# A change to a kernel

A Trainium2 kernel in raw Bass. Each change is traced through the code before it is run; then its result is given, and at the end why.

## The inputs

The reference program's inputs, by name, type and shape:

~~~text
x: float32 [6250, 256]
src: int32 [100000]
dst: int32 [100000]
edge_attr_256: float32 [100000, 256]
edge_attr_64: float32 [100000, 64]
edge_weight: float32 [100000]
L0_gnn_W: float32 [256, 256]
L0_gnn_att_src: float32 [4, 64]
L0_gnn_att_dst: float32 [4, 64]
L0_gnn_bias: float32 [256]
L0_gnn_prelu_a: float32 [1]
L1_gnn_W1: float32 [256, 256]
L1_gnn_b1: float32 [256]
L1_gnn_W2: float32 [256, 256]
L1_gnn_b2: float32 [256]
L1_gnn_gamma: float32 [256]
L1_gnn_beta: float32 [256]
L2_gnn_W: float32 [256, 256]
L2_gnn_b: float32 [256]
L3_gnn_Wq: float32 [256, 256]
L3_gnn_bq: float32 [256]
L3_gnn_Wk: float32 [256, 256]
L3_gnn_bk: float32 [256]
L3_gnn_Wv: float32 [256, 256]
L3_gnn_bv: float32 [256]
L3_gnn_We: float32 [64, 32]
L3_gnn_be: float32 [32]
L3_gnn_Wo: float32 [256, 256]
L3_gnn_bo: float32 [256]
L3_gnn_ln1_g: float32 [256]
L3_gnn_ln1_b: float32 [256]
L3_gnn_ln2_g: float32 [256]
L3_gnn_ln2_b: float32 [256]
L3_gnn_W1: float32 [256, 1024]
L3_gnn_b1: float32 [1024]
L3_gnn_W2: float32 [1024, 256]
L3_gnn_b2: float32 [256]
L3_gnn_alpha: float32 [1]
L3_gnn_beta: float32 [1]
~~~

## The kernel

This version passes the check below. Parts that the changes do not touch are left out, as marked.

~~~python
import numpy as np
from contextlib import ExitStack, contextmanager
import concourse.bass as bass
from concourse import mybir
F32 = mybir.dt.float32
I32 = mybir.dt.int32
BF16 = mybir.dt.bfloat16
ALU = mybir.AluOpType
ACT = mybir.ActivationFunctionType
AX = mybir.AxisListType
P = 128
N = 6250
E = 100000
D = 256
# ... lines 15 to 21 left out
STEPS = -(-(EDGE_TILES + NODE_TILES - 1) // (GROUP * RING)) * GROUP * RING
# ... lines 23 to 31 left out
BIG = 1.0e30
# ... lines 33 to 36 left out
    def sem(name):
        held.append(nc.alloc_semaphore(name=name))
        return held[-1]
# ... lines 40 to 44 left out
    def __init__(self, eng, sem, base=0):
        self.eng, self.sem, self.base, self.n = eng, sem, base, 0
    def tick(self, ins):
        ins.then_inc(self.sem, 1)
        self.n += 1
        return ins
# ... lines 51 to 95 left out
    def sb(name, shape, dt=F32):
        return ctx.enter_context(nc.sbuf_tensor(name, shape, dt))
    def dram(name, shape, dt=F32):
        return nc.dram_tensor(name, shape, dt, kind="Internal").ap()
    k.lane = sb("lane", [P, 1])
    k.iota = sb("iota", [P, P])
    k.ident = sb("ident", [P, P])
# ... lines 103 to 112 left out
    k.psum = ctx.enter_context(nc.psum_tensor("psum", [P, 8, 512], F32))
# ... lines 114 to 152 left out
def transpose_pair(pe, psum_bank, rows, ident, halves=2):
# ... lines 154 to 158 left out
def prepare(nc, k, src, dst, weight, gcn_bias, x, w, att_src, att_dst, bias):
    with ExitStack() as ctx:
        def sb(name, shape, dt=F32):
            return ctx.enter_context(nc.sbuf_tensor(name, shape, dt))
        sem = ctx.enter_context(semaphores(nc))
# ... lines 164 to 195 left out
        link = sb("p_link", [1, 4, STEPS])
# ... lines 197 to 251 left out
        def _(pool):
# ... lines 253 to 265 left out
            pool.dma_start(k.rows_link.rearrange("(o a) s -> o a s", o=1), link[:]).then_inc(tables_stored, 16)
# ... lines 267 to 275 left out
        def _(act):
            act.dma_start(bias_row[:], gcn_bias.partition_broadcast(P)).then_inc(bias_landed, 16)
            act.wait_ge(bias_landed, 16)
            for half in k.gcn[1].rearrange("(h t p) d -> h p t d", h=2, p=P):
                act.dma_start(half, bias_row[:].unsqueeze(1).to_broadcast([P, NT // 2, D])).then_inc(table_out, 16)
            act.wait_ge(zeroed, 1)
            for table in k.gcn[2:]:
                for half in table.rearrange("(h t p) d -> h p t d", h=2, p=P):
                    act.dma_start(half, zero[:].unsqueeze(1).to_broadcast([P, NT // 2, D])).then_inc(table_out, 16)
# ... lines 285 to 293 left out
        def _(dve):
# ... lines 295 to 323 left out
            ch.tick(dve.tensor_scalar(k.anti[:], k.iota[:], k.lane[:, 0:1], float(P - 1), ALU.add, ALU.is_equal))
# ... lines 325 to 336 left out
            ch.then(dve.tensor_tensor(last[:], ps[0:NODE_TILES, 0, 0:1], k.lane[0:NODE_TILES, :], ALU.add))
# ... lines 338 to 362 left out
            ch.tick(dve.tensor_scalar(k.first_gap[:], k.dloc[:], 0.0, -BIG, ALU.is_lt, ALU.mult))
            ch.then(dve.tensor_scalar(k.last_gap[:], k.dloc[:], float(P - 1), -BIG, ALU.is_gt, ALU.mult))
# ... lines 365 to 387 left out
            ch.tick(dve.tensor_scalar(flat(mask[:]), flat(dlocbuf[:]), 0.0, -BIG, ALU.is_lt, ALU.mult))
            ch.then(dve.tensor_scalar(flat(above[:]), flat(dlocbuf[:]), float(P - 1), -BIG, ALU.is_gt, ALU.mult))
# ... lines 390 to 393 left out
            ch.then(dve.tensor_scalar(stop[:, :, 1:P], stop[:, :, 1:P], -BIG, None, ALU.mult))
            dve.sem_inc(stop_ready, 1)
            ch.wait()
            ch.tick(dve.tensor_scalar(k.first_gap[:], k.first_gap[:], -BIG, None, ALU.mult))
            ch.tick(dve.tensor_scalar(k.last_gap[:], k.last_gap[:], -BIG, None, ALU.mult))
            ch.then(dve.tensor_tensor(joint[:, 1:STEPS], ends[:, 0, 1:STEPS], ends[:, 1, 0:STEPS - 1], ALU.not_equal))
            ch.then(dve.tensor_scalar(joint[:, 1:STEPS], joint[:, 1:STEPS], -BIG, None, ALU.mult))
            ch.then(dve.tensor_tensor(ends[:, 0, :], ends[:, 0, :], ends[:, 1, :], ALU.not_equal))
            ch.then(dve.tensor_scalar(ends[:, 0, :], ends[:, 0, :], -BIG, None, ALU.mult))
            ch.tick(dve.tensor_tensor(link[:, 0, :], ends[:, 0, :], joint[:, 0:STEPS], ALU.min))
            ch.tick(dve.tensor_tensor(link[:, 1, :], ends[:, 0, ::-1], joint[:, STEPS:0:-1], ALU.min))
            ch.tick(dve.tensor_copy(link[:, 2, :], joint[:, 0:STEPS]))
            ch.then(dve.tensor_copy(link[:, 3, :], joint[:, STEPS:0:-1]))
# ... lines 407 to 424 left out
        def _(pe):
# ... lines 426 to 469 left out
            for it in passes(pe, NODE_PASSES):
                for b in range(PAIRS):
# ... lines 472 to 474 left out
                    transpose_pair(pe, k.psum[:, TURN_BANK + b % BANKS], xin[b], k.ident[:]).then_inc(turned, 1)
# ... lines 476 to 484 left out
def gat_edges(nc, k):
    H = 4
    SB = P // H
# ... lines 488 to 490 left out
    W = D + 2 * H + 1
    T = SB + 1
    NADD = SB + 2
    SETUP = 5
    with ExitStack() as ctx:
        def sb(name, shape, dt=F32):
            return ctx.enter_context(nc.sbuf_tensor(name, shape, dt))
        sem = ctx.enter_context(semaphores(nc))
        idx = [sb(f"e0_idx{u}", [P, SB], I32) for u in range(2)]
        rows = [sb(f"e0_rows{u}", [P, SB, W]) for u in range(2)]
# ... lines 501 to 504 left out
        join = [sb(f"e0_join{u}", [1, 2, H, T]) for u in range(2)]
        gap = [sb(f"e0_gap{u}", [1, 2, H, SB]) for u in range(2)]
        far = [sb(f"e0_far{u}", [1, 2, H, T]) for u in range(2)]
        logit = sb("e0_logit", [P, H, SB])
        local = sb("e0_local", [P, P])
        links = sb("e0_links", [1, 2, H, SB])
        step_down = sb("e0_step_down", [1, H])
# ... lines 512 to 515 left out
        scale = sb("e0_scale", [P, H])
# ... lines 517 to 521 left out
        (spread_ready, looked_up, logit_ready, turned, local_ready, ends_ready, links_ready, step_ready, shrink_ready,
         back_ready, arg_ready, weight_ready, weighed, half_weighed, onehot_ready, summed, added, chain, cleared, half_cleared) = (
             sem(f"e0_{n}") for n in (
                 "spread_ready", "looked_up", "logit_ready", "turned", "local_ready", "ends_ready", "links_ready",
                 "step_ready", "shrink_ready", "back_ready", "arg_ready", "weight_ready", "weighed", "half_weighed", "onehot_ready",
                 "summed", "added", "chain", "cleared", "half_cleared"))
# ... lines 528 to 531 left out
        def _(sp):
            sp.wait_ge(cleared, SETUP)
            for it in ends_apart(sp, ROUNDS):
                for u in range(2):
# ... lines 536 to 540 left out
                    for a in range(2):
                        at = n * SB if a == 0 else (STEPS - SB) - n * SB
                        for to, row, lo in ((join, a, 1), (gap, 2 + a, 0)):
                            sp.dma_start(to[u][0:1, a, :, lo:lo + SB],
                                         k.rows_link[row:row + 1, bass.ds(at, SB)].unsqueeze(1)
                                         .to_broadcast([1, H, SB])).then_inc(tables_landed[u], 16)
# ... lines 547 to 566 left out
        def _(act):
            for u in range(2):
                act.copy(idx[u][:], k.src_idx[:, u * SB:(u + 1) * SB]).then_inc(idx_ready, 1)
            def weigh(n, u, q):
                for s in range(q * GROUP, (q + 1) * GROUP):
                    for h in range(H // 2, H):
                        at = slice(h * (D // H), (h + 1) * (D // H))
                        ins = act.activation(rows[u][:, s, at], rows[u][:, s, at], ACT.Copy,
                                             scale=rows[u][:, s, D + h:D + h + 1])
                ins.then_inc(half_weighed, 1)
            for it in ends_apart(act, ROUNDS):
                for u in range(2):
                    n = it * 2 + u
                    start = isinstance(it, int) and it == 0 and u == 0
                    for q in range(GB):
                        if not start:
                            if q == 0:
                                act.wait_ge(weight_ready, 2 * n)
# ... lines 585 to 588 left out
                        if q == 5:
                            act.wait_ge(step_ready, n + 1)
                            act.activation(shrink[:], step_down[:], ACT.Exp).then_inc(shrink_ready, 1)
                    act.wait_ge(arg_ready, n + 1)
                    act.activation(k.psum[:, WEIGHT, 0:P], logit[:].rearrange("p h s -> p (h s)"), ACT.Exp
                                   ).then_inc(weight_ready, 1)
                    act.activation(by_step(rows[u][:, :, D:D + H]), logit[:], ACT.Exp).then_inc(weight_ready, 1)
            act.wait_ge(weight_ready, 2 * BLOCKS)
# ... lines 597 to 599 left out
        def _(pe):
# ... lines 601 to 613 left out
            def add_up(n, u, q):
# ... lines 615 to 617 left out
                for s in range(GROUP):
                    pe.wait_ge(added, n * NADD + q * GROUP + s + (3 if q else 1))
                    pe.matmul(k.psum[:, s, 0:W], onehot[q % 2][:, s, :], rows[u][:, q * GROUP + s, :],
# ... lines 621 to 625 left out
            for it in ends_apart(pe, ROUNDS):
                for u in range(2):
# ... lines 628 to 630 left out
                    for q in range(GB):
                        if not start:
                            add_up(n - 1, 1 - u, q)
                        if q == 3:
                            pe.wait_ge(logit_ready, n + 1)
                            pe.transpose(k.psum[:, TURN, 0:P], logit[:].rearrange("p h s -> p (h s)"), k.ident[:]
                                         ).then_inc(turned, 1)
                        if q == 4:
                            pe.wait_ge(local_ready, n + 1)
                            pe.matmul(k.psum[0:1, TURN, P:2 * P], local[:, P - 1:P], k.ident[:], start=True, stop=True)
                            pe.matmul(k.psum[0:1, TURN, 2 * P:3 * P], local[:, 0:1], k.anti[:], start=True, stop=True
                                      ).then_inc(ends_ready, 1)
                            pe.transpose(k.psum[:, BACK, 0:P], local[:], k.ident[:])
# ... lines 644 to 658 left out
        def _(dve):
            OPS = 13
            dve.sem_inc(spread_ready, RING)
            dve.sem_inc(added, GROUP)
# ... lines 663 to 665 left out
            for u in range(2):
                setup.tick(dve.memset(join[u][:], -BIG))
                setup.tick(dve.memset(far[u][:], -BIG))
            setup.wait()
            assert setup.n == SETUP
            dve.wait_ge(half_cleared, 1)
            def spread_group(n, u, q):
# ... lines 673 to 675 left out
                if q == 0:
                    dve.tensor_scalar(first[u][:], drow[0][:, 0:1], k.lane[:, 0:1], None, ALU.is_equal)
                dve.tensor_scalar(spread[q % 2][:], drow[q % RING][:], k.lane[:, 0:1], None, ALU.is_equal
# ... lines 679 to 684 left out
            def weigh(n, u, q):
                if q == 0:
                    dve.wait_ge(weight_ready, 2 * n + 2)
# ... lines 688 to 690 left out
                dve.tensor_tensor(half, half, w.unsqueeze(3).to_broadcast([P, GROUP, H // 2, D // H]), ALU.mult
                                  ).then_inc(weighed, 1)
            def rescale(n, j):
                at = k.acc[:, bass.ds(j, 1), :].rearrange("p o w -> p (o w)")
                dve.wait_ge(added, n * NADD + GROUP)
                dve.tensor_tensor(at[:, 0:D].rearrange("p (h c) -> p h c", h=H),
                                  at[:, 0:D].rearrange("p (h c) -> p h c", h=H),
                                  scale[:].unsqueeze(2).to_broadcast([P, H, D // H]), ALU.mult).then_inc(added, 1)
                dve.tensor_tensor(at[:, D:D + H], at[:, D:D + H], scale[:], ALU.mult).then_inc(added, 1)
            def add_group(n, q, js):
                for s in range(GROUP):
                    st = q * GROUP + s
                    dve.wait_ge(summed, n * SB + st + 1 + 2 * SB)
                    dve.wait_ge(added, n * NADD + 2 + st + GROUP)
                    at = k.acc[:, bass.ds(js[st % 16], 1), :].rearrange("p o w -> p (o w)")
                    dve.tensor_tensor(at, at, k.psum[:, s, 0:W], ALU.add).then_inc(added, 1)
# ... lines 707 to 716 left out
            def local_max(n, it, u, ch):
                dve.wait_ge(turned, n + 1)
                dve.wait_ge(tables_landed[u], (it + 1) * (16 * (H + 4)))
                ch.then(dve.tensor_tensor_scan(local[:], stop[u][:, 0:P], k.psum[:, TURN, 0:P], -BIG,
                                               ALU.add, ALU.max))
                dve.tensor_tensor_scan(local[:, ::-1], stop[u][:, P:0:-1], local[:, ::-1], -BIG, ALU.add, ALU.max
                                       ).then_inc(local_ready, 1)
            def link_steps(n, u, ch):
                dve.wait_ge(ends_ready, n + 1)
                ends = k.psum[0:1, TURN, P:3 * P].rearrange("o (a h s) -> o a h s", a=2, h=H)
                ch.tick(dve.tensor_copy(far[u][:, 0, :, 0], far[1 - u][:, 0, :, SB]))
                ch.then(dve.tensor_copy(far[u][:, :, :, 1:T], ends))
                ch.then(dve.tensor_tensor_scan(far[u][:].rearrange("o a h s -> o (a h s)"),
                                               join[u][:].rearrange("o a h s -> o (a h s)"),
                                               far[u][:].rearrange("o a h s -> o (a h s)"), -BIG, ALU.add, ALU.max))
                dve.tensor_tensor(links[:], far[u][:, :, :, 0:SB], gap[u][:], ALU.add).then_inc(links_ready, 1)
                ch.then(dve.tensor_tensor(step_down[:], far[u][:, 0, :, 0], far[u][:, 1, ::-1, SB], ALU.subtract))
                dve.tensor_scalar(step_down[:], step_down[:], 0.0, None, ALU.min).then_inc(step_ready, 1)
            def find_top(n, u, ch):
                dve.wait_ge(back_ready, n + 1)
                steps = bass.ds(n * SB, SB)
                wide = lambda t: t[:, steps].unsqueeze(1).to_broadcast([P, H, SB])
                per_head = lambda t: t.rearrange("p (h s) -> p h s", h=H)
                ch.tick(dve.tensor_tensor(reach[:, 0], per_head(k.psum[:, BACK, P:2 * P]), wide(k.first_gap), ALU.add))
                ch.tick(dve.tensor_scalar(scale[:], k.psum[:, BACK, 3 * P:3 * P + H], -1.0, first[u][:, 0:1],
# ... lines 742 to 747 left out
                dve.tensor_copy(rows[u][:, :, D + 2 * H:W], k.is_last[:, steps].unsqueeze(2))
            for q in range(GB):
                spread_group(0, 0, q)
            for it in ends_apart(dve, ROUNDS):
                for u in range(2):
# ... lines 753 to 756 left out
                    for q in range(GB):
# ... lines 758 to 777 left out
                        if q == 7:
                            dve.tensor_tensor(logit[:], logit[:], top[:], ALU.subtract).then_inc(arg_ready, 1)
                            ch.then(dve.tensor_scalar(scale[:], scale[:], 1.0, None, ALU.add))
# ... lines 781 to 798 left out
def one_hot(dve, k, out, g):
    return dve.tensor_tensor(out[:], k.iota[:].unsqueeze(1).to_broadcast([P, GROUP, P]),
                             k.dloc[:, bass.ds(g * GROUP, GROUP)].unsqueeze(2).to_broadcast([P, GROUP, P]),
# ... lines 802 to 804 left out
def over_tiles(row, width=D):
    return row.unsqueeze(1).to_broadcast([P, 2, width])
# ... lines 807 to 823 left out
    ch.then(dve.scalar_tensor_tensor(out=shift[:], in0=mean_var[:, :, 0], scalar=-1.0, in1=std[:],
                                     op0=ALU.mult, op1=ALU.mult))
def norm_rows(act, out, value, std, shift):
    for t in range(2):
        ins = act.activation(out[:, t, :], value[:, t, :], ACT.Identity, bias=shift[:, t:t + 1], scale=std[:, t:t + 1])
    return ins
def gat_finish(nc, k, x, slope):
    H = 4
    with ExitStack() as ctx:
        def sb(name, shape, dt=F32):
            return ctx.enter_context(nc.sbuf_tensor(name, shape, dt))
        sem = ctx.enter_context(semaphores(nc))
# ... lines 836 to 859 left out
        def per_head(table, m):
            return table[:, bass.ds(2 * m, 2), :].unsqueeze(3).to_broadcast([P, 2, H, D // H])
# ... lines 862 to 877 left out
        def _(act):
            act.wait_ge(diff_ready, 1)
            act.activation(scaled[:], scaled[:], ACT.Exp)
            act.activation(own[:], own[:], ACT.Exp).then_inc(exps_ready, 1)
            act.wait_ge(coef_ready, 1)
            def weigh_own(it, b):
                m = it * PAIRS + b
                act.wait_ge(loads[b], (it + 1) * 32)
                for t in range(2):
                    for h in range(H):
                        at = slice(h * (D // H), (h + 1) * (D // H))
                        ins = act.activation(hin[b][:, t, at], hin[b][:, t, at], ACT.Copy,
                                             scale=own[:, bass.ds(2 * m + t, 1), h])
# ... lines 891 to 894 left out
            def norm(it, b):
                m = it * PAIRS + b
                act.wait_ge(scale_ready, m + 1)
                for t in range(2):
                    ins = act.activation(k.acc[:, bass.ds(2 * m + t, 1), 0:D].rearrange("p o d -> p (o d)"),
                                         y[b][:, t, :], ACT.Identity, bias=shift[b][:, t:t + 1],
                                         scale=std[b][:, t:t + 1])
# ... lines 902 to 904 left out
        def _(dve):
# ... lines 906 to 910 left out
            flag = k.acc[:, :, D + 2 * H:D + 2 * H + 1].to_broadcast([P, NT, H])
# ... lines 912 to 914 left out
            ch.then(dve.tensor_scalar(den[:], flag, -1.0, BIG, ALU.add, ALU.mult))
# ... lines 916 to 928 left out
            def weigh_sums(it, b):
# ... lines 930 to 932 left out
                for t in range(2):
                    a = scaled[:, bass.ds(2 * m + t, 1), :].rearrange("p o h -> p (o h)")
                    ch.tick(dve.tensor_tensor(
                        y[b][:, t].rearrange("p (h c) -> p h c", h=H),
                        k.acc[:, bass.ds(2 * m + t, 1), 0:D].rearrange("p o (h c) -> p (o h) c", h=H),
                        a.unsqueeze(2).to_broadcast([P, H, D // H]), ALU.mult))
# ... lines 939 to 952 left out
            def scale(it, b):
# ... lines 954 to 959 left out
            staged([(1, weigh_sums), (2, scale), (1, combine)])(dve)
def gin_edges(nc, k, src_cols, edge_attr):
# ... lines 962 to 968 left out
    with ExitStack() as ctx:
        def sb(name, shape, dt=F32):
            return ctx.enter_context(nc.sbuf_tensor(name, shape, dt))
        sem = ctx.enter_context(semaphores(nc))
# ... lines 973 to 982 left out
        src_landed, slots_ready, slot_chain, idx_ready, passed, moved, added, msg_ready = (
            sem(f"g_{n}") for n in ("src_landed", "slots_ready", "slot_chain", "idx_ready", "passed", "moved", "added",
# ... lines 985 to 996 left out
        class Group:
            def __init__(self, r, h, q):
# ... lines 999 to 1003 left out
                self.live = not isinstance(r, int) or self.g < GROUPS
# ... lines 1005 to 1035 left out
        def _(act):
# ... lines 1037 to 1039 left out
            def move_group(at):
                act.wait_ge(attr_landed[at.q % BATCH], (at.r * 2 + at.q // BATCH + 1) * 16)
                act.wait_ge(added, at.g + 1)
                act.copy(flat(k.psum[:, 4 + 2 * (at.q % 2):6 + 2 * (at.q % 2), :]), flat(attr[at.q % BATCH][:])
                         ).then_inc(moved, 1)
            def relu_group(at):
                act.wait_ge(added, at.g + 1 + 2)
# ... lines 1047 to 1056 left out
            for r, h in walk(act):
                for q in range(ROUND):
                    if not Group(r, h, q).live:
# ... lines 1060 to 1068 left out
        def _(dve):
            dve.sem_inc(added, 2)
# ... lines 1071 to 1081 left out
            ch.then(dve.tensor_scalar(by_group(base_at), by_group(k.step_j)[:, :, 0:1].to_broadcast([1, GROUPS, GROUP]),
# ... lines 1083 to 1089 left out
            def add_group(at):
                dve.wait_ge(gathered[at.q], (at.r + 1) * (16 * GROUP))
                dve.wait_ge(moved, at.g + 1)
                dve.tensor_tensor(tiles_of(at), flat(k.psum[:, 4 + 2 * (at.q % 2):6 + 2 * (at.q % 2), :]),
                                  tiles_of(at), ALU.add).then_inc(added, 1)
            def sum_group(at, j):
                dve.wait_ge(summed, at.g + 1 + 2)
                dve.wait_ge(stepped, at.g + 2)
                to = k.acc[:, bass.ds(j, GROUP), :]
                dve.tensor_tensor(to, to, parts[:, at.q % 2 * GROUP:at.q % 2 * GROUP + GROUP, :], ALU.add
# ... lines 1100 to 1102 left out
            for r, h in walk(dve):
                for q in range(ROUND):
                    if not Group(r, h, q).live:
                        continue
                    if Group(r, h, q + 1).live:
# ... lines 1108 to 1114 left out
        def _(pe):
            pe.sem_inc(summed, 2)
            pe.wait_ge(slots_ready, 2)
            for r, h in walk(pe):
                for q in range(ROUND):
                    at = Group(r, h, q)
                    if not at.live:
                        continue
                    if q % 2 == 0:
                        m = load_indices(nc, pe, slot_at, at.g * GROUP, 2 * GROUP, RING_TILES - 1)
                        to = load_indices(nc, pe, part_at, at.g * GROUP, 2 * GROUP, 2 * GROUP - 1)
# ... lines 1126 to 1132 left out
                    for s in range(GROUP):
                        st = q % 2 * GROUP + s
                        pe.matmul(parts[:, bass.ds(to[st], 1), :].rearrange("p o d -> p (o d)"), onehot[q % 2][:, s, :],
# ... lines 1136 to 1139 left out
def turn_pair(pe, bank, rows, ident):
    for h in range(2):
        for t in range(2):
            at = (h * 2 + t) * P
            ins = pe.transpose(bank[:, at:at + P], rows[:, t, h * P:(h + 1) * P], ident)
    return ins
def gin_nodes(nc, k, w1, b1, w2, b2, gamma, beta, w_next):
    with ExitStack() as ctx:
        def sb(name, shape, dt=F32):
            return ctx.enter_context(nc.sbuf_tensor(name, shape, dt))
        sem = ctx.enter_context(semaphores(nc))
# ... lines 1151 to 1240 left out
        def _(pe):
# ... lines 1242 to 1248 left out
            def turn_z(it, b):
                m = it * PAIRS + b
                pe.wait_ge(z_copied, m + 1)
                turn_pair(pe, k.psum[:, Z_BANK], k.acc[:, 2 * m:2 * m + 2, 0:D], k.ident[:]).then_inc(z_turned, 1)
# ... lines 1253 to 1267 left out
            def turn_out(it, b):
# ... lines 1269 to 1271 left out
                turn_pair(pe, k.psum[:, OUT_BANK], out[b], k.ident[:]).then_inc(out_turned, 1)
# ... lines 1273 to 1316 left out
def gcn_edges(nc, k, edge_feat, we):
    with ExitStack() as ctx:
        def sb(name, shape, dt=F32):
            return ctx.enter_context(nc.sbuf_tensor(name, shape, dt))
        sem = ctx.enter_context(semaphores(nc))
        away = sb("c_away", [P, STEPS])
        earlier = sb("c_earlier", [P, P])
# ... lines 1324 to 1327 left out
        before = [sb(f"c_before{b}", [P, GROUP]) for b in range(2)]
# ... lines 1329 to 1331 left out
        update = [sb(f"c_update{q}", [P, GROUP, D]) for q in range(RING)]
# ... lines 1333 to 1375 left out
        def _(dve):
# ... lines 1377 to 1380 left out
            ch.then(dve.tensor_scalar(earlier[:], k.iota[:], k.lane[:, 0:1], None, ALU.is_lt))
            ch.then(dve.tensor_scalar(away[:], away[:], k.lane[:, 0:1], None, ALU.add))
# ... lines 1383 to 1485 left out
def gcn_nodes(nc, k, gamma, beta, wq, wk, wv, bqkv):
    with ExitStack() as ctx:
        def sb(name, shape, dt=F32):
            return ctx.enter_context(nc.sbuf_tensor(name, shape, dt))
        sem = ctx.enter_context(semaphores(nc))
# ... lines 1491 to 1575 left out
        def _(pe):
# ... lines 1577 to 1589 left out
            def turn_xn(it, b):
# ... lines 1591 to 1593 left out
                turn_pair(pe, k.psum[:, b % BANKS], xn[b], k.ident[:]).then_inc(turned, 1)
# ... lines 1595 to 1665 left out
def att_edges(nc, k):
    H = 8
    DH = D // H
    SB = P // H
# ... lines 1670 to 1673 left out
    HOLD = BUFS * GB
    SLOT = 2 * D + H
    W = D + H
    T = SB + 1
    NADD = SB + 2
    LEAD = 4
# ... lines 1680 to 1686 stand in the diff
        sem = ctx.enter_context(semaphores(nc))
        idx = [sb(f"s3_idx{u}", [P, SB], I32) for u in range(BUFS)]
        rows = [sb(f"s3_rows{u}", [P, SB, SLOT]) for u in range(BUFS)]
        drow = [sb(f"s3_drow{q}", [P, GROUP * P], BF16) for q in range(GB)]
        edge_rows = [sb(f"s3_edge_rows{q}", [P, GROUP * DH]) for q in range(GB)]
        spread = [sb(f"s3_spread{b}", [P, GROUP * P]) for b in range(2)]
        apart = sb("s3_apart", [P, GROUP, P], BF16)
        onehot = [sb(f"s3_onehot{b}", [P, GROUP, P]) for b in range(2)]
        one, minus_lane = sb("s3_one", [P, 1]), sb("s3_minus_lane", [P, 1])
        off = sb("s3_off", [P, GROUP * P], BF16)
        logit = [sb(f"s3_logit{u}", [P, H, SB]) for u in range(BUFS)]
        first = [sb(f"s3_first{u}", [P, 1]) for u in range(BUFS)]
        stop = sb("s3_stop", [P, P + 1])
        local = sb("s3_local", [P, P + 2])
        join, far_gap = sb("s3_join", [2, H, T]), sb("s3_far_gap", [4, H, T])
        far, gap = far_gap[0:2], far_gap[2:4]
        select = sb("s3_select", [4, 4, P])
# ... lines 1704 to 1710 stand in the diff
        (tables_landed, cleared, idx_ready, passed, spread_ready, rows_moved, ep_added, looked_up, dotted,
         reduced, logit_ready, turned, scanned, local_ready, ends_ready, far_chain, far_ready, back_ready, topped,
         arg_ready, weight_ready, pool_weighed, act_weighed, off_ready, apart_ready, onehot_ready, summed, added) = (
             sem(f"s3_{n}") for n in (
                 "tables_landed", "cleared", "idx_ready", "passed", "spread_ready", "rows_moved", "ep_added",
                 "looked_up", "dotted", "reduced", "logit_ready", "turned", "scanned", "local_ready", "ends_ready",
                 "far_chain", "far_ready", "back_ready", "topped", "arg_ready", "weight_ready", "pool_weighed",
                 "act_weighed", "off_ready", "apart_ready", "onehot_ready", "summed", "added"))
        block = ctx.enter_context(nc.Block())
# ... lines 1720 to 1725 stand in the diff
                yield n
            with long_loop(eng, 0, (BLOCKS - 4) // BUFS) as it:
                for c in range(BUFS):
                    yield Block(it, c)
            for n in range(BLOCKS - 2, BLOCKS + 2):
                yield n
# ... lines 1732 to 1734 left out
        class Group:
            def __init__(self, n, q, by=0):
# ... lines 1737 to 1739 left out
                if isinstance(n, int):
                    n += shift
                    self.n, self.u, self.turn = n, n % BUFS, n // BUFS
                    self.live = 0 <= n < BLOCKS
                else:
                    c = n.c + 2 + shift
                    self.n, self.u, self.turn = n.it * BUFS + c, c % BUFS, n.it + c // BUFS
                    self.live = True
# ... lines 1748 to 1754 left out
        def _(sp):
            sp.wait_ge(cleared, SETUP)
# ... lines 1757 to 1764 left out
            def load_tables(at):
                wait_if_any(sp, back_ready, at.n)
                sp.dma_start(stop[:], k.rows_stop[bass.ds(at.n * SB, SB), :].unsqueeze(0)
                             .to_broadcast([H, SB, P + 1])).then_inc(tables_landed, 16)
                for a in range(2):
                    begin = at.n * SB if a == 0 else (STEPS - SB) - at.n * SB
                    for to, row, lo in ((join, a, 1), (gap, 2 + a, 0)):
                        sp.dma_start(to[a:a + 1, :, lo:lo + SB],
                                     k.rows_link[row:row + 1, bass.ds(begin, SB)].unsqueeze(1)
                                     .to_broadcast([1, H, SB])).then_inc(tables_landed, 16)
# ... lines 1775 to 1777 left out
            for n in periods(sp):
                for q in range(GB):
                    ahead = Group(n, q, GB)
                    if ahead.live:
                        load_dst(ahead)
                        load_rows(ahead)
                    if q == 2 and Group(n, q).live:
                        load_tables(Group(n, 0))
        @block.gpsimd
        def _(pool):
# ... lines 1788 to 1797 left out
            def weigh(at):
                pool.wait_ge(weight_ready, 2 * at.n + 2)
                mine = rows[at.u][:, at.steps, D:D + ON_POOL * DH].rearrange("p s (h c) -> p s h c", h=ON_POOL)
                w = rows[at.u][:, at.steps, 2 * D:2 * D + ON_POOL]
                pool.tensor_tensor(mine, mine, w.unsqueeze(3).to_broadcast([P, GROUP, ON_POOL, DH]), ALU.mult
# ... lines 1803 to 1805 left out
            for n in periods(pool):
                for q in range(GB):
                    if Group(n, q, LEAD).live:
                        gather(Group(n, q, LEAD))
                    if Group(n, q, -WEIGH).live:
                        weigh(Group(n, q, -WEIGH))
        @block.scalar
        def _(act):
            act.wait_ge(cleared, SETUP)
            for u in range(2):
                act.copy(idx[u][:], k.src_idx[:, u * SB:(u + 1) * SB]).then_inc(idx_ready, 1)
            def spread_group(at):
# ... lines 1818 to 1822 left out
                if at.q == 0:
                    act.activation(first[at.u][:], off[:, 0:1], ACT.Relu, bias=one[:, 0:1], scale=-1.0)
                act.activation(spread[at.b][:], off[:], ACT.Relu, bias=one[:, 0:1], scale=-1.0
                               ).then_inc(spread_ready, 1)
            def move_rows(at):
                act.wait_ge(rows_landed[at.q], (at.n + 1) * 16)
                wait_if_any(act, ep_added, at.g)
                act.copy(k.psum[:, EP, 0:GROUP * DH], edge_rows[at.q][:]).then_inc(rows_moved, 1)
            def part(at):
                wait_if_any(act, onehot_ready, at.g)
                for s in range(GROUP):
                    ins = act.activation(apart[:, s, :], k.iota[:], ACT.Abs,
                                         bias=k.dloc[:, bass.ds(at.g * GROUP + s, 1)], scale=-1.0)
                ins.then_inc(apart_ready, 1)
            def mark(at):
                wait_if_any(act, summed, (at.g - 1) * GROUP)
                act.wait_ge(apart_ready, at.g + 1)
                act.activation(flat(onehot[at.b][:]), flat(apart[:]), ACT.Relu, bias=one[:, 0:1], scale=-1.0
                               ).then_inc(onehot_ready, 1)
            def weigh(at):
                act.wait_ge(weight_ready, 2 * at.n + 2)
                for s in range(at.q * GROUP, (at.q + 1) * GROUP):
                    for h in range(ON_POOL, H):
                        mine = rows[at.u][:, s, D + h * DH:D + (h + 1) * DH]
                        ins = act.activation(mine, mine, ACT.Copy, scale=rows[at.u][:, s, 2 * D + h:2 * D + h + 1])
                ins.then_inc(act_weighed, 1)
            def expo(at):
# ... lines 1850 to 1856 stand in the diff
            for q in range(2):
                spread_group(Group(0, q))
            move_rows(Group(0, 0))
            for n in periods(act):
                for q in range(GB):
                    if Group(n, q, 2).live:
                        spread_group(Group(n, q, 2))
                    at = Group(n, q, -WEIGH)
                    if at.live:
                        part(at)
                    if q == 2 and block_before(n, 1).live:
                        expo(block_before(n, 1))
                    if at.live:
                        weigh(at)
                    if Group(n, q, 1).live:
                        move_rows(Group(n, q, 1))
                    if at.live:
                        mark(at)
                    if q == 2 and block_before(n, -2).live:
                        next_index(block_before(n, -2))
        @block.tensor
        def _(pe):
            pe.wait_ge(cleared, SETUP)
# ... lines 1880 to 1888 left out
            def add_up(at):
# ... lines 1890 to 1892 left out
                for s in range(GROUP):
                    if at.q == 0:
                        wait_if_any(pe, added, (at.n - 1) * NADD + 2 + (GB - 1) * GROUP + s + 1)
                    else:
                        pe.wait_ge(added, at.n * NADD + 2 + (at.q - 1) * GROUP + s + 1)
                    pe.matmul(k.psum[:, s, 0:W], onehot[at.b][:, s, :], rows[at.u][:, at.q * GROUP + s, D:SLOT],
                              start=True, stop=True).then_inc(summed, 1)
            def turn(at):
                pe.wait_ge(logit_ready, at.n + 1)
                pe.transpose(link[:, 0:P], logit[at.u][:].rearrange("p h s -> p (h s)"), k.ident[:]).then_inc(turned, 1)
            def ends(at):
                pe.wait_ge(local_ready, at.n + 1)
                pe.transpose(link[:, P:2 * P], local[:, 1:P + 1], k.ident[:])
                pe.matmul(link[0:2, 3 * P:4 * P], local[:, P:P + 2], k.ident[:], start=True, stop=False)
                pe.matmul(link[0:2, 3 * P:4 * P], local[:, 0:2], anti[:], start=False, stop=True).then_inc(ends_ready, 1)
            def hand_back(at):
                pe.wait_ge(far_ready, at.n + 1)
                steps = bass.ds(at.n * SB, SB)
                wide = lambda t: t[:, steps].unsqueeze(1).to_broadcast([P, H, SB])
                per_head = lambda t: t.rearrange("p (h s) -> p h s", h=H)
                fwd, back = per_head(link[:, 2 * P:3 * P]), per_head(link[:, 3 * P:4 * P])
                pe.matmul(fwd, select[:, 0, :], far_gap[:, :, 0:SB], start=True, stop=False)
                pe.matmul(fwd, ident16[:], wide(k.first_gap), start=False, stop=True)
                pe.matmul(back, select[:, 1, :], far_gap[:, ::-1, SB - 1::-1], start=True, stop=False)
                pe.matmul(back, ident16[:], wide(k.last_gap), start=False, stop=True)
                pe.matmul(link[:, 0:H], select[:, 2, :], far_gap[:, :, 0], start=True, stop=False)
                pe.matmul(link[:, 0:H], select[:, 3, :], far_gap[:, ::-1, SB], start=False, stop=True
                          ).then_inc(back_ready, 1)
            look_up(Group(0, 0))
            for n in periods(pe):
                for q in range(GB):
                    done = block_before(n, 1)
                    if q == 0 and done.live:
                        ends(done)
                    if Group(n, q, 1).live:
                        look_up(Group(n, q, 1))
                    if Group(n, q, -SUM).live:
                        add_up(Group(n, q, -SUM))
                    if q == 0 and done.live:
                        hand_back(done)
                    if q == GB - 1 and Group(n, q).live:
                        turn(Group(n, q))
        @block.vector
        def _(dve):
            ch = Chain(dve, cleared)
            ch.tick(dve.memset(k.acc[:, 0:1, 0:D], 0.0))
            ch.tick(dve.memset(k.shared[:, :, D:W], 0.0))
            ch.tick(dve.memset(one[:], 1.0))
# ... lines 1941 to 1946 stand in the diff
            for a in range(4):
                ch.tick(dve.tensor_scalar(is_row[:, a:a + 1], k.lane[0:4, :], float(a), None, ALU.is_equal))
            ch.wait()
            ch.tick(dve.tensor_scalar(select[:, 2, :], k.iota[0:4, :], 0.0, is_row[:, 0:1], ALU.mult, ALU.add))
            ch.then(dve.tensor_scalar(select[:, 3, :], k.iota[0:4, :], 0.0, is_row[:, 1:2], ALU.mult, ALU.add))
            ch.tick(dve.tensor_scalar(select[:, 0, :], select[:, 2, :], is_row[:, 2:3], None, ALU.add))
            ch.then(dve.tensor_scalar(select[:, 1, :], select[:, 3, :], is_row[:, 3:4], None, ALU.add))
            ch.then(dve.tensor_scalar(select[:, 3, :], select[:, 3, :], -1.0, None, ALU.mult))
            assert ch.n == SETUP
            def keys(at):
                return rows[at.u][:, at.steps, 0:D]
            def add_features(at):
                dve.wait_ge(gathered[at.slot], (at.turn + 1) * (16 * GROUP))
                dve.wait_ge(rows_moved, at.g + 1)
                to = keys(at).rearrange("p s (h c) -> p s h c", h=H)
                ep = k.psum[:, EP, 0:GROUP * DH].rearrange("p (s c) -> p s c", s=GROUP)
                dve.tensor_tensor(to, to, ep.unsqueeze(2).to_broadcast([P, GROUP, H, DH]), ALU.add).then_inc(ep_added, 1)
# ... lines 1964 to 1972 left out
            def finish_logits(at):
                dve.wait_ge(reduced, at.g + 1)
                w = k.weight[:, bass.ds(at.n * SB, SB)].unsqueeze(1).to_broadcast([P, H, SB])
                dve.scalar_tensor_tensor(out=logit[at.u][:], in0=logit[at.u][:], scalar=float(DH) ** -0.5, in1=w,
                                         op0=ALU.mult, op1=ALU.mult).then_inc(logit_ready, 1)
            def scan_on(at):
                dve.wait_ge(turned, at.n + 1)
                dve.wait_ge(tables_landed, (at.n + 1) * (16 * TABLES))
                dve.tensor_tensor_scan(local[:, 1:P + 1], stop[:, 0:P], link[:, 0:P], -BIG, ALU.add, ALU.max
                                       ).then_inc(scanned, 1)
            def scan_back(at):
                dve.wait_ge(scanned, at.n + 1)
# ... lines 1985 to 2000 stand in the diff
                dve.tensor_reduce(top[:].rearrange("p h s -> p (h s)"),
                                  link[:, P:4 * P].rearrange("p (a f) -> p f a", a=3), AX.X, ALU.max
                                  ).then_inc(topped, 1)
                dve.tensor_scalar(step_down[:], link[:, 0:H], 0.0, first[at.u][:, 0:1], ALU.min, ALU.mult)
            def below_top(at):
                dve.wait_ge(topped, at.n + 1)
                dve.tensor_tensor(logit[at.u][:], logit[at.u][:], top[:], ALU.subtract).then_inc(arg_ready, 1)
            def sums_of(j):
                return k.acc[:, bass.ds(j, 1), :].rearrange("p o w -> p (o w)")
            def rescale(at, j):
                to = sums_of(j)
                dve.wait_ge(weight_ready, 2 * at.n + 2)
# ... lines 2013 to 2020 stand in the diff
                st = at.q * GROUP + s
                dve.wait_ge(summed, at.g * GROUP + s + 1)
                dve.wait_ge(added, at.n * NADD + 2 + st)
                to = sums_of(j[s])
                dve.scalar_tensor_tensor(out=to, in0=to, scalar=k.keep[:, bass.ds(at.g * GROUP + s, 1)],
                                         in1=k.psum[:, s, 0:W], op0=ALU.mult, op1=ALU.add).then_inc(added, 1)
            for n in periods(dve):
                for q in range(GB):
                    at, done, sums = Group(n, q), block_before(n, 1), Group(n, q, -ADD)
                    j = None
                    if sums.live:
                        j = load_indices(nc, dve, k.step_j, sums.g * GROUP, GROUP, NODE_TILES - 1)
                    if at.live:
                        add_features(at)
                    if q == 0 and done.live:
                        scan_on(done)
                    if sums.live and sums.q == 0:
                        rescale(sums, j[0])
                    add_step(sums, 0, j)
                    if q == 0 and done.live:
                        scan_back(done)
                    if at.live:
                        times_query(at)
                    if q == 0 and done.live:
                        carry_on(done)
                    add_step(sums, 1, j)
                    if at.live:
                        reduce_heads(at)
                    if q == 1 and done.live:
                        find_top(done)
                    add_step(sums, 2, j)
                    if q == 0 and done.live:
                        take_ends(done)
                    if q == 1 and done.live:
                        below_top(done)
                    if q == GB - 1 and at.live:
                        finish_logits(at)
                    if q == 0 and done.live:
                        link_steps(done)
                    add_step(sums, 3, j)
def att_nodes(nc, k, wo, w1, w2, b1, rows, mixes, out_dram):
    H = 8
    FF = 1024
    NF = FF // P
    with ExitStack() as ctx:
        def sb(name, shape, dt=F32):
            return ctx.enter_context(nc.sbuf_tensor(name, shape, dt))
        sem = ctx.enter_context(semaphores(nc))
# ... lines 2069 to 2113 left out
        def _(pool):
            pool.wait_ge(share_ready, 1)
            def average(it, b):
                m = it * PAIRS + b
                pool.wait_ge(avg_turned, m + 1)
                for t in range(2):
                    w = share[:, bass.ds(2 * m + t, 1), :].rearrange("p o h -> p (o h)")
                    ins = pool.tensor_tensor(
                        avg[b % 3][:, t].rearrange("p (h c) -> p h c", h=H),
                        k.acc[:, bass.ds(2 * m + t, 1), 0:D].rearrange("p o (h c) -> p (o h) c", h=H),
                        w.unsqueeze(2).to_broadcast([P, H, D // H]), ALU.mult)
# ... lines 2125 to 2160 left out
        def _(pe):
# ... lines 2162 to 2186 left out
            def turn_avg(it, b):
# ... lines 2188 to 2190 left out
                turn_pair(pe, k.psum[:, AVG_BANK], avg[b % 3], k.ident[:]).then_inc(avg_turned, 1)
# ... lines 2192 to 2201 left out
            def turn_xn(it, b):
# ... lines 2203 to 2205 left out
                turn_pair(pe, k.psum[:, XN_BANK], y[b], k.ident[:]).then_inc(xn_turned, 1)
# ... lines 2207 to 2262 left out
def build(nc, a, out):
    with ExitStack() as ctx:
# ... lines 2265 to 2267 left out
        with scope("acc", [P, NT, D + 9]) as k.acc:
            with scope("is_last", [P, STEPS]) as k.is_last, scope("anti", [P, P]) as k.anti:
# ... lines 2270 to 2290 left out
def layout(i):
# ... lines 2292 to 2295 left out
    def column(name):
        return np.ascontiguousarray(i[name].reshape(-1, P).T)
    return {
        "x": padded(i["x"], NP, 0), "src": index("src", 0), "dst": index("dst", DST_PAD),
        "src_cols": np.ascontiguousarray(index("src", 0)[:TILE_COLS].T),
        "weight": index("edge_weight", 0), "edge_attr": padded(i["edge_attr_256"], EA_TILES * P, 0),
        "edge_feat": np.ascontiguousarray(padded(i["edge_attr_64"], EA_TILES * P, 0).T),
# ... lines 2303 to 2326 left out
~~~

## The check

Each version is built for the chip and then run in the instruction-level simulator with its race detector on. The run must end, and the outputs must be finite and agree with the reference within bounds. A version can fail by a data race, a semaphore race, a deadlock, NaN or inf, wrong values, a read of memory that it has not written, or a refusal by the build. The simulator fills memory that was never written with NaN and refuses most reads of bytes that still belong to an earlier tile. The race detector takes semaphore waits and drains, with what follows from them, as order. Queue order serves between TensorE's matmuls and transposes, except in the row-tile case below; on another engine it does not order a compute instruction's write after an earlier compute instruction's read, whatever the distance. It also counts as data races, when nothing orders them, two engines on one PSUM bank and 32-partition quadrant, reads included; two matmuls from different row tiles of one tiling mode into one bank and quadrant; and two Pool instructions in which different Q7 cores both read or both write the same 16 partitions, the cores being counted from each operand's start partition. A wait on an engine's compute instruction covers its earlier compute instructions. Most reads of SBUF or PSUM bytes last written under another tensor's name are refused, padding included.

## Change 1, to the kernel above

~~~diff
--- before.py
+++ after.py
@@ -1680,7 +1680,7 @@
     WEIGH, SUM, ADD = 6, 7, 8
     ON_POOL = 5
     LOOK, EP, LINK = 4, 6, 7
-    SETUP = 18
+    SETUP = 19
     with ExitStack() as ctx:
         def sb(name, shape, dt=F32):
             return ctx.enter_context(nc.sbuf_tensor(name, shape, dt))
@@ -1704,7 +1704,7 @@
         is_row = sb("s3_is_row", [4, 4])
         anti, ident16 = sb("s3_anti", [P, P]), sb("s3_ident16", [P, P], BF16)
         top = sb("s3_top", [P, H, SB])
-        step_down, scale = sb("s3_step_down", [P, H]), sb("s3_scale", [P, H])
+        step_down = sb("s3_step_down", [P, H])
         gathered = [sem(f"s3_gathered{q}") for q in range(HOLD)]
         drow_landed = [sem(f"s3_drow_landed{q}") for q in range(GB)]
         rows_landed = [sem(f"s3_rows_landed{q}") for q in range(GB)]
@@ -1720,6 +1720,8 @@
         dloc_rows = k.rows_dloc.rearrange("(o s) l -> o (s l)", o=1)
         by_step = lambda t: t.rearrange("p s h -> p h s")
         link = k.psum[:, LINK, :]
+        scale = k.psum[:, EP, P:P + H]
+        ends_in = k.psum[0:2, EP, 2 * P:2 * P + H * T].rearrange("a (h s) -> a h s", h=H)
         TABLES = 5
         def periods(eng):
             for n in (0, 1):
@@ -1850,7 +1852,7 @@
                 act.wait_ge(arg_ready, at.n + 1)
                 act.activation(by_step(rows[at.u][:, :, 2 * D:SLOT]), logit[at.u][:], ACT.Exp
                                ).then_inc(weight_ready, 1)
-                act.activation(scale[:], step_down[:], ACT.Exp).then_inc(weight_ready, 1)
+                act.activation(scale, step_down[:], ACT.Exp).then_inc(weight_ready, 1)
             def next_index(at):
                 wait_if_any(act, reduced, (at.n - 2) * GB)
                 act.copy(idx[at.u][:], k.src_idx[:, bass.ds(at.n * SB, SB)]).then_inc(idx_ready, 1)
@@ -1941,6 +1943,7 @@
             ch.tick(dve.tensor_scalar(minus_lane[:], k.lane[:], -1.0, None, ALU.mult))
             ch.tick(dve.memset(join[:], -BIG))
             ch.tick(dve.memset(far_gap[:], -BIG))
+            ch.tick(dve.memset(ends_in, -BIG))
             ch.tick(dve.memset(local[:], 0.0))
             ch.tick(dve.tensor_scalar(anti[:], k.iota[:], k.lane[:, 0:1], float(P - 1), ALU.add, ALU.is_equal))
             ch.tick(dve.tensor_copy(ident16[:], k.ident[:]))
@@ -1985,16 +1988,16 @@
                 dve.tensor_tensor_scan(local[:, P:0:-1], stop[:, P:0:-1], local[:, P:0:-1], -BIG, ALU.add, ALU.max
                                        ).then_inc(local_ready, 1)
             def carry_on(at):
-                dve.tensor_copy(far[0:1, :, 0], far[0:1, :, SB]).then_inc(far_chain, 1)
+                dve.tensor_copy(ends_in[0:1, :, 0], far[0:1, :, SB]).then_inc(far_chain, 1)
             def take_ends(at):
                 dve.wait_ge(ends_ready, at.n + 1)
                 dve.wait_ge(far_chain, 2 * at.n + 1)
-                dve.tensor_copy(far[:, :, 1:T], link[0:2, 3 * P:4 * P].rearrange("a (h s) -> a h s", h=H)
+                dve.tensor_copy(ends_in[:, :, 1:T], link[0:2, 3 * P:4 * P].rearrange("a (h s) -> a h s", h=H)
                                 ).then_inc(far_chain, 1)
             def link_steps(at):
                 dve.wait_ge(far_chain, 2 * at.n + 2)
                 dve.tensor_tensor_scan(far[:].rearrange("a h s -> a (h s)"), join[:].rearrange("a h s -> a (h s)"),
-                                       far[:].rearrange("a h s -> a (h s)"), -BIG, ALU.add, ALU.max
+                                       ends_in.rearrange("a h s -> a (h s)"), -BIG, ALU.add, ALU.max
                                        ).then_inc(far_ready, 1)
             def find_top(at):
                 dve.wait_ge(back_ready, at.n + 1)
@@ -2013,8 +2016,8 @@
                 wait_if_any(dve, added, at.n * NADD)
                 dve.tensor_tensor(to[:, 0:D].rearrange("p (h c) -> p h c", h=H),
                                   to[:, 0:D].rearrange("p (h c) -> p h c", h=H),
-                                  scale[:].unsqueeze(2).to_broadcast([P, H, DH]), ALU.mult).then_inc(added, 1)
-                dve.tensor_tensor(to[:, D:W], to[:, D:W], scale[:], ALU.mult).then_inc(added, 1)
+                                  scale.unsqueeze(2).to_broadcast([P, H, DH]), ALU.mult).then_inc(added, 1)
+                dve.tensor_tensor(to[:, D:W], to[:, D:W], scale, ALU.mult).then_inc(added, 1)
             def add_step(at, s, j):
                 if not at.live:
                     return
~~~

### Trace

1. The diff, hunk by hunk.
 - `SETUP = 19`: the threshold of the waits on `cleared` and of `assert ch.n == SETUP`.
 - `scale` loses its SBUF buffer; `step_down` stays in SBUF.
 - `scale = k.psum[:, EP, P:P + H]`: bank 6, 128 partitions, columns 128 to 135.
 - `ends_in`: bank 6, partitions 0 and 1, columns 256 to 256 + H*T.
 - `expo`: ScalarE writes `scale` into bank 6.
 - Setup: a new `dve.memset(ends_in, -BIG)` with one tick.
 - `carry_on`, `take_ends`: VectorE writes `ends_in` instead of `far`.
 - `link_steps`: the scan reads `ends_in` and still writes `far`.
 - `rescale`: both products read `scale` from bank 6.

2. Sizes. H = 8 and SB = 16, so T = 17 and H*T = 136. `add_step` is called for s = 0 to 3, so GROUP = 4, and GB = 4 follows. `EP, 0:GROUP * DH` is columns 0 to 127, `scale` is 128 to 135, and `ends_in` is 256 to 391. All fit in the 512 fp32 columns of one bank, and no bytes overlap.

3. Setup count. One tick is added and SETUP rises by one, from the passing 18 to 19, so the assertion holds. The printed waits of SP, ScalarE and TensorE name `SETUP`. SBUF only shrinks, by 32 bytes a partition.

4. Are the new operands legal? The Trainium skill's PSUM page allows 4-byte writes by VectorE and ScalarE, and at most one PSUM tensor input for a VectorE instruction.
 - The memset writes fp32.
 - `carry_on` reads SBUF and writes PSUM.
 - `take_ends` has one PSUM input (`link`) and a PSUM output.
 - The scan reads `join` from SBUF and `ends_in` from PSUM.
 - `rescale` takes `to` from SBUF and `scale` from PSUM.
 - `expo` reads SBUF.
 
 None breaks either rule.

5. Are the bytes written before they are read? Column 0 of row 1 in `ends_in` comes from the memset and stays -BIG, which suits a `join` of -BIG there. Column 0 of row 0 comes from `carry_on`, columns 1 to 16 from `take_ends`; `link_steps` waits `far_chain` at 2n+2, which covers both and reads afterwards. `scale` is written by `expo(n)` before the second increment of `weight_ready`, and `rescale` waits `2 * at.n + 2`. Both are written in time under the name `psum`.

6. Can `carry_on(n)` overwrite column 0 while the scan of n-1 still reads it? `link_steps(n-1)` increments `far_ready`; `hand_back` waits for that and increments `back_ready`; `find_top(n-1)` waits on `back_ready` in q = 1 of the same period. `carry_on(n)` comes a period later on the queue, so that chain orders it. The same chain covers `take_ends`.

7. Could the value of `scale` be replaced too early? `expo(n-1)` runs in period n at q = 2. `rescale` handles `Group(n, q, -8)`, block n-2, at q = 0. In period n, `rescale(n-2)` is queued before `below_top(n-1)` at q = 1, whose `arg_ready` gates `expo(n-1)`. A wait on an engine's compute instruction covers its earlier compute instructions, so the read precedes the overwrite. Values follow the intended dataflow.

8. Bank 6 now has more users. Before, the printed ones were ScalarE's `move_rows` write and VectorE's `add_features` read, kept apart both ways: `wait_if_any(act, ep_added, at.g)` holds the write of group g until group g-1 has been read, and `dve.wait_ge(rows_moved, at.g + 1)` holds the read. The PSUM page says ScalarE and VectorE on one bank and 32-partition quadrant collide even at disjoint columns, reads included. So every new VectorE access in bank 6 must be ordered against each `move_rows`, and the new `expo` write against each VectorE access.

9. First trip with a `done` block: n = 1, q = 0, g = 4, `done` is block 0.
 - VectorE: `add_features(4)` (its `ep_added` reaches 5), `scan_on(0)`, `scan_back(0)`, `times_query(4)`, `carry_on(0)`, `reduce_heads(4)`, `take_ends(0)`, `link_steps(0)`.
 - ScalarE in the same step: `spread_group(6)`, then `move_rows(Group(1, 0, 1))`, which is group 5 and waits for `rows_landed` and `ep_added` >= 5.
 
 That count is met by `add_features(4)` itself. The copy for group 5 may therefore start while VectorE goes through its scans and on to `carry_on(0)`.

10. Does something on VectorE hold `carry_on(0)` until `move_rows(5)` ends? The next wait for `rows_moved` >= 6 is in `add_features(5)`, at q = 1, after `carry_on`, `take_ends` and `link_steps`. The printed waits between are `turned` >= 1, `tables_landed`, `scanned` >= 1, `ends_ready` >= 1 and `far_chain`. `turned` comes from TensorE at the end of period 0; `ends_ready` comes from `ends(0)`, which needs `local_ready`, a VectorE increment. None needs ScalarE to have passed `move_rows(5)`.

11. The reverse: does `move_rows(5)` wait for `link_steps(0)`? Its printed waits stop at `ep_added` 5. Increments from `carry_on`, `take_ends` and `link_steps` go to `far_chain` and `far_ready`, which no printed ScalarE line waits for. Lines in `spread_group` and `times_query` are left out; the former precedes `move_rows(5)`, the latter stands before `carry_on`. Nothing printed gives an order, so ScalarE writes all four quadrants of bank 6 while VectorE writes `ends_in` in quadrant 0 of it. That is a PSUM bank conflict.

12. A middle trip repeats it. At step g = 4n, ScalarE's `move_rows(4n+1)` follows, of that step's VectorE instructions, only `add_features(4n)`, and `rescale(n-2)` reads `scale` over 128 partitions after that same `add_features`. Its `weight_ready` wait concerns an `expo` from the period before, and the `summed` waits of `add_step` depend on `mark` of group g-8, issued at ScalarE step g-2, before `move_rows(g+1)`. Once more unordered.

13. The `expo` write is also exposed. `expo(n-1)` at q = 2 is released by `below_top(n-1)` at VectorE's q = 1. VectorE's `add_features(4n+2)` needs only `rows_moved`, given by ScalarE one step earlier, so its read of bank 6 can overlap the `scale` write. In the last period with a `done` block but no live group, `move_rows` is absent and the pairs thin out, which does not undo the earlier ones.

14. Deadlock: no threshold or wait was added apart from SETUP, whose tick exists. The build meets legal operands, and the values would be right if timing allowed. The fault met first is the unordered pair in bank 6 at period 1, `move_rows(5)` against `carry_on(0)` with its two followers; the later `expo` and `rescale` pairs are of the same kind. The forecast is a data race reported on PSUM bank 6.

Verdict before the run: it fails with a data race (chance of passing: 4 in 100).

### Result

The version failed with a data race.

~~~text
PsumBankConflict: PSUM bank conflict (core 0): DVE WRITE(psum) and the earlier Activation WRITE(psum) both use PSUM bank 6, partitions 0-31, and nothing orders them: the earlier instruction is Activation instruction #3555 and engine DVE is only synchronized with Activation instructions through #3552.
Prior Instruction I-23524 : ACT TensorCopy wait:S[s3_ep_added]>=5 out=[dt.float32@psum_set+3072:[[4096, 128], [1, 128]]] in=[dt.float32@s3_edge_rows1_set:[[128, 128], [1, 128]]]  update:S[s3_rows_moved]++1
Current Instruction I-26809 : DVE TensorCopy out=[dt.float32@psum_set+3328:[[4096, 1], [17, 8]]] in=[dt.float32@s3_far_gap_set+16:[[136, 1], [17, 8]]]  update:S[s3_far_chain]++1
~~~

## Trying a fix

Step 10 found it: the prior write waiting `s3_ep_added` >= 5 is `move_rows(5)`; the current one, `s3_far_gap_set` to `psum_set+3328`, is `carry_on(0)`. DVE is synchronized only through Activation #3552, not #3555. Steps 12 and 13 name the sibling pairs, also mended.

~~~diff
--- before.py
+++ after.py
@@ -2035,5 +2035,9 @@
                         j = load_indices(nc, dve, k.step_j, sums.g * GROUP, GROUP, NODE_TILES - 1)
                     if at.live:
+                        if q == 2 and done.live:
+                            dve.wait_ge(weight_ready, 2 * done.n + 2)
                         add_features(at)
+                        if q == 0:
+                            dve.wait_ge(rows_moved, at.g + 2)
                     if q == 0 and done.live:
                         scan_on(done)
~~~

At q = 0 VectorE now waits for `move_rows(g+1)`; the next such copy needs the following `add_features`, so `rescale`, `carry_on`, `take_ends` and `link_steps` have bank 6 alone. At q = 2 `add_features` follows `expo`, which `arg_ready` already holds behind q = 1. Both waits point at ScalarE work that needs only earlier VectorE steps on the printed lines; a left-out wait in `spread_group` could still close a deadlock, which is unlikely. Chance of passing: 88 in 100.

The patched version passed the check.

The run confirms that the reported pair, which the wait at q = 0 orders, is closed and that the two waits bring no deadlock, so the forecast's guess about `spread_group`'s left-out lines held; the patched version was not run on a chip. The patch cures the fault and keeps `scale` and `ends_in` in bank 6. It gives up overlap: at q = 0 VectorE's later work follows `move_rows(g+1)`, even in period 0, where no `done` or `sums` is live. No run tested either wait alone, so none shows that the q = 2 wait is needed.

## Why change 1 failed

The rule that decides the case comes from the Trainium skill's PSUM page and the check: VectorE and ScalarE on one bank and quadrant need an order, even at disjoint columns.

In the kernel before the change, `move_rows` and `add_features` kept bank 6 apart through `ep_added` and `rows_moved`, and `far` and `scale` lay in SBUF. The change put the write of `carry_on(0)` into bank 6, while of VectorE's work `move_rows(5)` waits only for `add_features(4)` and VectorE first waits for `rows_moved` >= 6 in `add_features(5)`, after `carry_on(0)`.

A chip would be harmed if the writes overlap in time: the page measured this pairing raising `PSUM_COLLISION` on trn2, with colliding writes mostly dropped. This kernel on a chip: not run.

The trace in hindsight. Steps 9 and 10 hold and decided it. The recounts agree: group 5, `ep_added` 5, and columns 256 to 391 (8 × 17 = 136).

The result settles the doubt that step 11 left over the omitted lines of `spread_group` and `times_query`: they give no order before `carry_on(0)`. It does not show the `take_ends`, `link_steps`, `rescale` and `expo` pairs of steps 11 to 13, which no run reported. Step 13 also relies on `spread_group`'s omitted waits. Its claim that `add_features` needs only `rows_moved` is false as worded: the function also waits on `gathered[at.slot]`, and whether that bears on the pair rests on omitted lines.

The pass of the patched version bears out step 14's view that the values are right once the timing is.

To carry over. When VectorE or ScalarE operands move into spare columns of a PSUM bank that another engine already uses, check each new access against every access of that engine in the same bank and quadrant. A handshake that covers only the old reader and writer does not by itself cover later instructions on the reader's queue.
